# A change to a kernel

A Trainium2 kernel in raw Bass. Each change is traced through the code before it is run; then its result is given, and at the end why.

## The inputs

From the reference program:

~~~python
kernel_name = 'mk_perceiver_d1_seqx_r4_5c6122'
~~~

The reference program's inputs, by name, type and shape:

~~~text
x: float32 [8, 64, 256]
ctx_1024: float32 [8, 1601, 256]
L0_xattn_Wq: float32 [256, 256]
L0_xattn_bq: float32 [256]
L0_xattn_Wk: float32 [256, 256]
L0_xattn_bk: float32 [256]
L0_xattn_Wv: float32 [256, 256]
L0_xattn_bv: float32 [256]
L0_xattn_Wo: float32 [256, 256]
L0_xattn_bo: float32 [256]
L0_attn_key: float32 [4, 512, 256]
L0_attn_value: float32 [4, 512, 256]
L0_attn_in_proj_weight: float32 [768, 256]
L0_attn_out_proj_weight: float32 [256, 256]
L0_ffn_Wg: float32 [256, 8]
L0_ffn_bg: float32 [8]
L0_ffn_W1: float32 [8, 256, 1024]
L0_ffn_b1: float32 [8, 1024]
L0_ffn_W2: float32 [8, 1024, 256]
L0_ffn_b2: float32 [8, 256]
~~~

## The kernel

This version passes the check below. Parts that the changes do not touch are left out, as marked.

~~~python
from contextlib import ExitStack
import concourse.bass as bass
from concourse import mybir
F32 = mybir.dt.float32
F32R = mybir.dt.float32r
BF16 = mybir.dt.bfloat16
ACT = mybir.ActivationFunctionType
ALU = mybir.AluOpType
AX = mybir.AxisListType
P = 128
B, Q, D = 8, 64, 256
S = 1601
H, DK = 16, 16
DC = D // P
HG = P // DK
G = H // HG
PAIRS = HG // 2
TOK = B * Q
TT = TOK // P
KT = -(-S // P)
ROWS = [min(P, S - P * k) for k in range(KT)]
CW = 402
CH = [0, 400, 800, S - CW]
NC = len(CH)
EDGE = [0] + [c + CW for c in CH]
# ... lines 26 to 29 left out
STACK = len(Q_STACK) * DK
E, HID = 8, 1024
HC = HID // P
EPS = 1e-5
SCALE = 0.25
FAR = -1e30
# ... lines 36 to 41 left out
PIECES = 4
PIECE = DC * HID // PIECES
# ... lines 44 to 53 left out
FIRST_SPLIT = {0: [(0, 0), (0, 1)], 1: [(0, 2)], 2: [(0, 3)], 6: [(1, 0)], 8: [(1, 1)], 9: [(1, 2)]}
FIRST_STEPS = 12
LOAD_AT = [1, 3, 9, 12]
SHIFT_AT = KT - 1
# ... lines 58 to 64 stand in the diff
    def __init__(self, before, batch_after, chain, own=True):
        self.before = before
        self.at = {}
        self.ahead = {}
        order = []
        for s in range(STEPS):
            bi, k = divmod(s, KT)
            self.ahead[s], row = step_units(k, own, batch_after > bi, CHAIN_AT.get(s, []) if chain else [])
            self.at[s] = []
            for kind, u in row:
                self.at[s].append((len(order), kind, u))
# ... lines 76 to 82 left out
    def wait_filled(self, eng, sem, n):
        eng.wait_ge(sem, self.before[0] + n + 1)
    def wait_read_act(self, eng, by_act, kind):
        n = next(n for s in range(STEPS) for n, k, _ in self.at[s] if k == kind)
        eng.wait_ge(by_act, self.before[1] + self.counts(n + 1)[1])
    def wait_read_before(self, eng, by_act, s):
        n = sum(len(self.at[j]) for j in range(s))
        eng.wait_ge(by_act, self.before[1] + self.counts(n)[1])
    def wait_free(self, eng, by_act, by_dve, n):
        if n < RING:
            if n == 0 and not (isinstance(self.before[1], int) and self.before[1] == 0):
                eng.wait_ge(by_act, self.before[1])
                eng.wait_ge(by_dve, self.before[2])
            return
        a, d = self.counts(n - RING + 1)[1:]
        if self.by_act[n - RING]:
            eng.wait_ge(by_act, self.before[1] + a)
        else:
            eng.wait_ge(by_dve, self.before[2] + d)
# ... lines 102 to 116 left out
def add(a, b, times=1):
    return tuple(x + times * y for x, y in zip(a, b))
def runs():
# ... lines 120 to 126 left out
        prologue.at[s] = [(len(order) + i, *r) for i, r in enumerate(row)]
        order += [kind for kind, _ in row]
    prologue.by_act = [k in READ_BY_ACT for k in order]
    first = Units(prologue.total(), 2, False)
# ... lines 131 to 134 left out
    last = Units(add(start, middle_total, TT - 2), 1, True)
    tail = Units(add(last.before, last.total()), 0, True, False)
    return prologue, first, middle, last, tail
PROLOGUE, FIRST, MIDDLE, LAST, TAIL = runs()
def perceiver_kernel(nc, x, ctx_t, w_t, wg_t, biases, bo_row, bg_row, w1, b1, w2, b2, eye, masks, causal, out):
    stack = ExitStack()
    with stack:
        def sem(name):
            return stack.enter_context(nc.semaphore(name))
        def sb(name, shape, dt=F32, where=stack):
            return where.enter_context(nc.sbuf_tensor(name, shape, dt))
# ... lines 146 to 149 left out
        zero = sb("zero", [P, 1])
# ... lines 151 to 158 left out
        b1_sb = sb("b1_sb", [P, E, HC])
        b2_sb = sb("b2_sb", [E, D])
        x_all = sb("x_all", [P, TT, D])
        xn2_hi = sb("xn2_hi", [P, DC, TOK], F32R)
        xn2_lo = sb("xn2_lo", [P, DC, TOK], F32R)
# ... lines 164 to 192 left out
        earlier = sb("earlier", [P, E, E])
# ... lines 194 to 196 left out
        with attn:
# ... lines 198 to 208 left out
            probs = sb("probs", [P, 2, G * 512], F32, attn)
            prob_sum = sb("prob_sum", [P, G * 512], F32, attn)
# ... lines 211 to 216 left out
            with pro:
                w_raw = sb("w_raw", [P, 2, DC, D], F32, pro)
                xn_all = sb("xn_all", [P, TT, D], F32, pro)
                xn_all_t = sb("xn_all_t", [P, DC, TOK], F32, pro)
                q_rest = sb("q_rest", [P, B, G, Q], F32, pro)
                q_mid = sb("q_mid", [P, B, G, Q], BF16, pro)
                q_lo = sb("q_lo", [P, B, G, Q], BF16, pro)
            SHARED = -(-5 * TOK * G * 4 // (S * 2))
# ... lines 225 to 236 stand in the diff
            i = c * 2 // NC
            lo = HALVES[i][0]
            return k_parts[i][:, part, g, EDGE[c] - lo:EDGE[c + 1] - lo]
        q_dram = nc.dram_tensor("q_dram", (STACK, HG, B, G * Q), BF16, kind="Internal").ap()
# ... lines 241 to 278 left out
        scores_done = sem("scores_done")
        exp_done = sem("exp_done")
        pv_done = sem("pv_done")
        summed = sem("summed")
        denom_done = sem("denom_done")
# ... lines 284 to 293 left out
        tile_done = sem("tile_done")
        w_in = [sem(f"w_in{i}") for i in range(2)]
        w_hi_done = sem("w_hi_done")
        w_split = sem("w_split")
        h_psum = sem("h_psum")
        h_ready = sem("h_ready")
        h_split = sem("h_split")
        y_chunk = sem("y_chunk")
# ... lines 302 to 309 stand in the diff
            def load(b, c):
                if not (is_first(b) and c < 2):
                    sp.wait_ge(ctx_lo_done, b * NC + c - 1)
                sp.dma_start(ctx_raw[:, c % 2, :, 0:EDGE[c + 1] - EDGE[c]],
                             ctx_t[b, :, :, EDGE[c]:EDGE[c + 1]]).then_inc(ctx_in[c % 2], 16)
            def save_keys(b, i):
                sp.wait_ge(k_lo_done, b * K_UNITS + (i + 1) * K_UNITS // 2)
                if not is_first(b):
                    sp.wait_ge(k_stacked[i], b * 16 * len(K_STACK))
                for part in range(PARTS):
                    sp.dma_start(k_dram[i][part].rearrange("i h g k -> h i (g k)"),
                                 k_parts[i][:, part].rearrange("p g k -> p (g k)")).then_inc(k_saved[i], 16)
            def stack_keys(b, i):
                sp.wait_ge(k_saved[i], (b + 1) * 16 * PARTS)
                rows = k_dram[i].rearrange("r i h g k -> (r i) (h g) k")
                lo, hi = HALVES[i]
                at = 0
                for first, last in K_STACK:
# ... lines 328 to 333 stand in the diff
            sp.dma_start(w_raw[:, :, :, :], w_t[:, 6:8]).then_inc(kv_weights_in, 16)
            sp.dma_start(ident[:, :], eye).then_inc(consts_in, 16)
            load(0, 0)
            sp.dma_start(bias_sb[:, :, :], biases).then_inc(consts_in, 16)
            load(0, 1)
            for dst, src in ((bo_sb[:, :], bo_row), (bg_sb[:, :], bg_row), (wg_sb[:, :, :], wg_t),
                             (b1_sb[:, :, :], b1), (b2_sb[:, :], b2), (causal_sb[:, :], causal)):
                sp.dma_start(dst, src).then_inc(late_in, 16)
            load(0, 2)
            load(0, 3)
            sp.wait_ge(q_split, 1)
            for r, part in enumerate(Q_STACK):
                sp.dma_start(q_dram[r * DK:(r + 1) * DK].rearrange("i h b q -> h i (b q)"),
                             (q_hi, q_mid, q_lo)[part][:, :, :, :].rearrange("p b g q -> p (b g q)")).then_inc(q_saved, 16)
            sp.wait_ge(q_saved, 16 * len(Q_STACK))
# ... lines 349 to 356 left out
            def tile(t, more):
                for s in range(STEPS):
                    bi, k = divmod(s, KT)
                    b = 2 * t + bi
                    if k == 0:
                        if not is_first(b):
                            sp.wait_ge(scores_done, b * KT)
# ... lines 364 to 369 stand in the diff
                        save_keys(b + 1, 1)
                    elif k == 7 and more > bi:
                        sp.wait_ge(scores_done, b * KT + -(-HALVES[0][1] // P))
                        stack_keys(b + 1, 0)
                    if k in LOAD_AT and more == 2:
                        load(b + 2, LOAD_AT.index(k))
            tile(0, 2)
            with sp.Fori(1, TT - 1) as t:
# ... lines 378 to 392 stand in the diff
        def _(pool):
            nc.gpsimd.memset(zero[:, :], 0.0).then_inc(consts_made, 1)
            nc.gpsimd.memset(neg_half[:, :], -0.5).then_inc(exponent_made, 1)
            nc.gpsimd.memset(ones_bf[:, :], 1.0).then_inc(consts_made, 1)
# ... lines 397 to 401 left out
            def inverse_root(n, width=1):
                pool.wait_ge(stats_ready, n)
                nc.gpsimd.tensor_tensor(rstd[:, 0:width], var_eps[:, 0:width], neg_half[:, 0:width],
# ... lines 405 to 420 left out
            pool.wait_ge(kv_weights_split, 2)
            pool.wait_ge(q_saved, 16 * len(Q_STACK))
            nc.gpsimd.memset(k_stack[STACK:STACK + 1, 0:SHARED, :], 1.0).then_inc(ones_row, 1)
            def tile(t, more, chain):
# ... lines 425 to 441 stand in the diff
                        inverse_root(2 * t)
                    if chain and "y2" in CHAIN_AT.get(s, []):
                        inverse_root(2 * t + 1)
            tile(0, 2, False)
            with pool.Fori(1, TT - 1) as t:
                tile(t, 2, True)
            tile(TT - 1, 1, True)
            inverse_root(2 * TT)
            inverse_root(2 * TT + 1)
        @block.scalar
        def _(act):
            def split_hi(b, c):
                act.wait_ge(ctx_in[c % 2], 16 * (2 * b + c // 2 + 1))
                nc.scalar.activation(ctx_hi[:, :, EDGE[c]:EDGE[c + 1]], ctx_raw[:, c % 2, :, 0:EDGE[c + 1] - EDGE[c]],
                                     ACT.Copy).then_inc(ctx_hi_done, 1)
            def middle_parts(units, s, b):
                for n, kind, u in units.at[s]:
                    if kind == "K":
                        c, g = divmod(u, G)
                        act.wait_ge(read_dve, units.before[2] + units.counts(n + 1)[2])
                        nc.scalar.activation(key_part(1, c, g), k_rest[:, u % 2, 0:EDGE[c + 1] - EDGE[c]],
                                             ACT.Copy).then_inc(k_mid_done, 1)
            def unit(units, n, kind, u, t, b, parity):
# ... lines 465 to 468 left out
                if kind == "K":
# ... lines 470 to 472 left out
                    nc.scalar.activation(key_part(0, c, g), src[:, EDGE[c] - CH[c]:CW],
                                         ACT.Identity, bias=bias_sb[:, 1, g:g + 1]).then_inc(k_hi_done, 1)
                elif kind in ("V", "VL"):
                    nc.scalar.activation(v_sb[0:ROWS[u], u * D:u * D + D], src[0:ROWS[u], 0:D],
                                         ACT.Copy).then_inc(read_act, 1)
                elif kind == "X":
                    nc.scalar.activation(q_stack[STACK:STACK + 1, parity, :, u, :],
                                         src[STACK:STACK + 1, :].rearrange("p (h q) -> p h q", h=HG),
                                         ACT.Copy).then_inc(read_act, 1)
                elif kind == "xt1":
                    nc.scalar.activation(xn_t[:, :, :].rearrange("p c n -> p (c n)"), src[:, 0:D],
                                         ACT.Copy).then_inc(read_act, 1)
# ... lines 485 to 489 left out
                elif kind == "v":
                    nc.scalar.activation(v2[:, :], src[:, 0:D], ACT.Copy).then_inc(read_act, 1)
# ... lines 492 to 496 left out
                elif kind == "xt2":
                    nc.scalar.activation(xn_t[:, :, :].rearrange("p c n -> p (c n)"), src[:, 0:D],
                                         ACT.Copy).then_inc(read_act, 1)
# ... lines 500 to 506 left out
                elif kind == "gt":
                    nc.scalar.activation(gates_t[:, :], src[0:E, 0:P], ACT.Copy).then_inc(read_act, 1)
# ... lines 509 to 524 left out
            nc.scalar.activation(xn_all_t[:, :, :], bank[:, 0:DC, :], ACT.Copy).then_inc(xt_ready, 1)
            prepare(0)
            act.wait_ge(q_psum, 1)
            for g in range(G):
                nc.scalar.activation(q_hi[:, :, g, :], bank[:, 2 + g, :].rearrange("p (b q) -> p b q", b=B),
                                     ACT.Identity, bias=bias_sb[:, 0, g:g + 1]).then_inc(q_hi_done, 1)
            act.wait_ge(q_rest_done, G)
# ... lines 532 to 537 stand in the diff
                    b = 2 * t + bi
                    n = b * KT + k
                    act.wait_ge(scores_done, n + 1)
                    if not (is_first(b) and k < 2):
                        act.wait_ge(pv_done, n - 1)
                        act.wait_ge(summed, n - 1)
                    nc.scalar.activation(probs[0:ROWS[k], s % 2, :].rearrange("p (g n) -> p g n", g=G),
# ... lines 545 to 550 stand in the diff
            with act.Fori(1, TT - 1) as t:
# ... lines 552 to 583 stand in the diff
                experts(p, True)
            experts(E // 2 - 1, False)
        @block.vector
        def _(dve):
            links = [0, 0]
            def link(ins):
                links[0] += 1
                ins.then_inc(dve_step, 1)
                dve.wait_ge(dve_step, links[1] + links[0])
            def statistics(src, at=0):
                link(nc.vector.bn_stats(stats[:, at, :], src))
# ... lines 595 to 600 left out
            def split_lo(b, c):
                dve.wait_ge(ctx_hi_done, b * NC + c + 1)
                nc.vector.tensor_tensor(ctx_lo[:, :, EDGE[c]:EDGE[c + 1]], ctx_raw[:, c % 2, :, 0:EDGE[c + 1] - EDGE[c]],
                                        ctx_hi[:, :, EDGE[c]:EDGE[c + 1]].bitcast(F32),
                                        ALU.subtract).then_inc(ctx_lo_done, 1)
            def finish_heads(src, dst, done, freed=None):
                both = src.rearrange("p (w s q) -> p w s q", w=2 * G, s=2)
                link(nc.vector.tensor_scalar(odd[:, :, :], both[:, :, 1, :], mask_sb[:, HG + 1:HG + 2], None, ALU.mult))
                ins = nc.vector.scalar_tensor_tensor(out=own[:, :, :], in0=both[:, :, 0, :], scalar=mask_sb[:, HG:HG + 1],
# ... lines 610 to 612 left out
                else:
                    ins.then_inc(read_dve, 1)
# ... lines 615 to 617 left out
            def on_diagonal(dst, values, done):
                nc.vector.tensor_tensor(dst, ident[:, :].unsqueeze(1).broadcast_to([P, G * PAIRS, P]),
                                        values.unsqueeze(2).broadcast_to([P, G * PAIRS, P]), ALU.mult).then_inc(done, 1)
# ... lines 621 to 688 left out
            def chain_between(units, s, t):
                if "y1" in CHAIN_AT.get(s - 1, []):
                    normalize(xn[:, :], x1[:, :], 2 * t + 2, xn1_ready)
                if "y2" in CHAIN_AT.get(s - 1, []):
                    normalize(xn[:, :], x1[:, :], 2 * t + 3, xn2_ready)
                for bi, after in ((0, "qk"), (1, "st01")):
                    if after in CHAIN_AT.get(s - 1, []):
                        units.wait_read_act(dve, read_act, after)
                        spread_own_queries(bi)
                if "router" in CHAIN_AT.get(s - 1, []):
                    route(units, t)
# ... lines 700 to 704 left out
            for w, hi, lo in ((0, wk_hi, wk_lo), (1, wv_hi, wv_lo)):
                link(nc.vector.tensor_copy(hi[:, :, :], w_raw[:, w]))
                nc.vector.tensor_tensor(lo[:, :, :], w_raw[:, w], hi[:, :, :].bitcast(F32),
                                        ALU.subtract).then_inc(kv_weights_split, 1)
# ... lines 709 to 712 left out
            def low_parts(units, s, b):
                for _, kind, u in units.at[s]:
                    if kind == "K":
                        c, g = divmod(u, G)
                        dve.wait_ge(k_mid_done, b * K_UNITS + u + 1)
                        nc.vector.tensor_tensor(key_part(2, c, g), k_rest[:, u % 2, 0:EDGE[c + 1] - EDGE[c]],
                                                key_part(1, c, g), ALU.subtract).then_inc(k_lo_done, 1)
# ... lines 720 to 732 left out
            for g in range(G):
                dve.wait_ge(q_hi_done, g + 1)
                nc.vector.scalar_tensor_tensor(
                    out=q_rest[:, :, g, :], in0=bank[:, 2 + g, :].rearrange("p (b q) -> p b q", b=B),
                    scalar=bias_sb[:, 0, g:g + 1], in1=q_hi[:, :, g, :], op0=ALU.add,
                    op1=ALU.subtract).then_inc(q_rest_done, 1)
            dve.wait_ge(q_mid_done, 1)
            nc.vector.tensor_tensor(q_lo[:, :, :, :], q_rest[:, :, :, :], q_mid[:, :, :, :], ALU.subtract)\
# ... lines 741 to 743 left out
            dve.wait_ge(late_in, LATE_DMAS * 16)
            nc.vector.tensor_copy(causal_bf[:, :], causal_sb[:, :])
            link(nc.vector.memset(earlier[:, :, :], 0.0))
            for e in range(1, E):
# ... lines 748 to 757 stand in the diff
                        finish_heads(bank[:, O, :], o_t[:, :, at:at + Q], o_ready)
                    if k == SHIFT_AT - 1 and more > bi:
                        n = max(n for j in range(s) for n, kind, _ in units.at[j] if kind == "M")
                        dve.wait_ge(read_dve, units.before[2] + units.counts(n + 1)[2])
                        find_shift()
                    for m, kind, u in units.at[s]:
                        unit(units, m, kind, u, t - 1, b + 1, (bi + 1) % 2)
                    low_parts(units, s, b + 1)
                    if chain:
# ... lines 767 to 772 stand in the diff
                links[0] = start
                links[1] = (t - 1) * TILE_LINKS
                tile(t, MIDDLE(t), 2, True)
            assert links[0] == start + TILE_LINKS, links[0] - start
            links[:] = [start + (TT - 2) * TILE_LINKS, 0]
# ... lines 778 to 817 stand in the diff
            with dve.Fori(1, E // 2 - 1) as p:
                links[0] = start
                links[1] = (p - 1) * per
# ... lines 821 to 828 stand in the diff
                n = 0
                for (a_hi, a_lo), (b_hi, b_lo) in pairs:
                    for lhs, rhs in ((a_hi, b_hi), (a_hi, b_lo), (a_lo, b_hi)):
                        n += 1
                        last = nc.tensor.matmul(dst, lhs, rhs, start=(start and n == 1),
                                                stop=(stop and n == 3 * len(pairs)), **more)
                return last
            def weigh_heads(dst_bank, at, lhs, p_rows, start, stop):
                for g in range(G):
                    for j in range(PAIRS):
                        ins = nc.tensor.matmul(dst_bank[32 * j:32 * j + 32, (at + g) * P:(at + g + 1) * P], lhs(g, j),
# ... lines 840 to 842 left out
            def transposes(dst):
                for c in range(DC):
                    ins = nc.tensor.transpose(dst[:, c * P:c * P + P], xn[:, c * P:c * P + P], ident[:, :])
                return ins
            def unit(units, n, kind, u, t, b, parity):
                dst = bank[:, UNIT + n % RING, :]
                units.wait_free(pe, read_act, read_dve, n)
                if kind == "K":
                    c, g = divmod(u, G)
                    pe.wait_ge(ctx_lo_done, b * NC + c + 1)
                    cols, keys = slice(g * P, g * P + P), slice(CH[c], CH[c] + CW)
                    ins = split_product(dst[:, 0:CW], [((wk_hi[:, d, cols], wk_lo[:, d, cols]),
                                                        (ctx_hi[:, d, keys], ctx_lo[:, d, keys])) for d in range(DC)])
                elif kind == "X":
                    if u == 0:
                        pe.wait_ge(shift_ready, b + 1)
                    ins = nc.tensor.matmul(dst[STACK:P, :], ones_bf[:, 0:P - STACK],
                                           shift[:, u * PAIRS:(u + 1) * PAIRS].rearrange("p j c -> p (j c)"),
                                           start=True, stop=True)
                elif kind in ("V", "VL"):
# ... lines 863 to 866 left out
                    ins = split_product(dst[0:ROWS[u], 0:D], [((ctx_hi[:, d, keys], ctx_lo[:, d, keys]),
                                                               (wv_hi[:, d, :], wv_lo[:, d, :])) for d in range(DC)])
                elif kind == "M":
# ... lines 870 to 874 left out
                    ins = nc.tensor.matmul(dst[:, 0:EDGE[c + 1] - EDGE[c]],
                                           qbd[:, g, 2 * j:2 * j + 2, :].rearrange("p s q -> p (s q)"),
                                           key_part(0, c, g), start=True, stop=True)
                elif kind == "y1":
# ... lines 879 to 881 left out
                    ins = nc.tensor.matmul(dst[:, 0:D], ones_f[0:1, :], bo_all[:, :], start=False, stop=True)
                elif kind == "xt1":
                    pe.wait_ge(xn1_ready, t + 1)
                    ins = transposes(dst)
                elif kind == "qk":
                    units.wait_read_act(pe, read_act, "xt1")
                    for w in range(2):
                        for g in range(G):
                            for c in range(DC):
                                ins = nc.tensor.matmul(dst[:, (w * G + g) * P:(w * G + g + 1) * P],
                                                       w_sb[:, 2 + w, c, g * P:g * P + P], xn_t[:, c, :],
                                                       start=(c == 0), stop=(c == DC - 1))
                elif kind == "v":
                    for c in range(DC):
                        ins = nc.tensor.matmul(dst[:, 0:D], xn_t[:, c, :], w_sb[:, 4, c, :], start=(c == 0),
                                               stop=(c == DC - 1))
                elif kind in ("s0", "s1"):
# ... lines 899 to 901 left out
                    for g in range(G):
                        for j in range(PAIRS):
                            m = g * PAIRS + j
                            ins = nc.tensor.matmul(dst[:, m * Q:m * Q + Q],
                                                   qbd2[:, g, 2 * j:2 * j + 2, :].rearrange("p s q -> p (s q)"),
                                                   k2_t[:, g, bi * Q:bi * Q + Q], start=True, stop=True)
                elif kind.startswith("st"):
                    bi, g = int(kind[2]), int(kind[3])
                    pe.wait_ge(shift2_ready, 2 * t + bi + 1)
                    half = dst[bi * Q:bi * Q + Q, :]
# ... lines 912 to 916 left out
                    ins = nc.tensor.matmul(half, causal_bf[:, :], ident_bf[:, :].unsqueeze(1).broadcast_to([P, PAIRS, P]),
                                           start=False, stop=True)
                elif kind in ("o0", "o1"):
# ... lines 920 to 925 left out
                    ins = weigh_heads(dst, G, lambda g, j: ones_f[rows, 0:32], probs2[rows, :], False, True)
                elif kind == "y2":
                    pe.wait_ge(o2_ready, 2 * (t + 1))
                    for g in range(G):
                        ins = nc.tensor.matmul(dst[:, 0:D], o2_t[:, g, :], w_sb[:, 5, g, :], start=(g == 0),
                                               stop=(g == G - 1))
                elif kind == "xt2":
                    pe.wait_ge(xn2_ready, t + 1)
                    ins = transposes(dst)
                elif kind == "router":
# ... lines 936 to 938 left out
                    ins = nc.tensor.matmul(dst[:, 0:E], ones_f[0:1, :], bg_sb[:, :], start=False, stop=True)
                elif kind == "gt":
                    pe.wait_ge(gates_ready, t + 1)
                    ins = nc.tensor.transpose(dst[0:E, 0:P], gate_tile[:, :], ident[:, :])
                elif kind == "b2":
                    units.wait_read_act(pe, read_act, "gt")
                    ins = nc.tensor.matmul(dst[:, 0:D], gates_t[:, :], b2_sb[:, :], start=True, stop=True)
                ins.then_inc(filled, 1)
            def scores(units, b, bi, k):
# ... lines 948 to 957 left out
                for g in range(G):
                    for h in range(HG):
                        ins = nc.tensor.matmul(bank[0:rows, 2 * buf + g, h * Q:h * Q + Q],
# ... lines 961 to 982 left out
            for t in range(TT):
                for c in range(DC):
                    ins = nc.tensor.transpose(bank[:, c, t * P:t * P + P], xn_all[:, t, c * P:c * P + P], ident[:, :])
            ins.then_inc(xt_psum, 1)
# ... lines 987 to 990 left out
            for g in range(G):
                for c in range(DC):
                    ins = nc.tensor.matmul(bank[:, 2 + g, :], w_sb[:, 0, c, g * P:g * P + P], xn_all_t[:, c, :],
                                           start=(c == 0), stop=(c == DC - 1))
            ins.then_inc(q_psum, 1)
            for c in range(DC):
                ins = nc.tensor.matmul(bank[0:1, O, 0:D], bias_sb[:, 2, c:c + 1], w_sb[:, 1, c, :], start=(c == 0),
                                       stop=(c == DC - 1))
            ins.then_inc(bo_psum, 1)
            for k in range(1, FIRST_STEPS):
                prepare(k)
            def tile(t, units):
                for s in range(STEPS):
# ... lines 1004 to 1015 left out
                    if k == 0 and not is_first(b):
                        weigh(b - 1, (bi + 1) % 2, KT - 1)
                    if k >= 2:
                        weigh(b, bi, k - 1)
                    for n, kind, u in units.at[s]:
# ... lines 1021 to 1023 left out
            pe.wait_ge(late_in, LATE_DMAS * 16)
            tile(0, FIRST)
            with pe.Fori(1, TT - 1) as t:
                tile(t, MIDDLE(t))
# ... lines 1028 to 1074 stand in the diff
    from concourse.bass_utils import run_bass_kernel_spmd
    def t(w):
        w = np.asarray(w)
        return w.T.reshape(DC, P, -1).transpose(1, 0, 2)
    f = {k: np.asarray(v) for k, v in a.items()}
    wi = f["L0_attn_in_proj_weight"]
    ctx = f["ctx_1024"].transpose(0, 2, 1).reshape(B, DC, P, S).transpose(0, 2, 1, 3)
    weights = np.stack([t(f["L0_xattn_Wq"]), t(f["L0_xattn_Wo"]), t(wi[0:D]), t(wi[D:2 * D]), t(wi[2 * D:3 * D]),
                        t(f["L0_attn_out_proj_weight"]), t(f["L0_xattn_Wk"]), t(f["L0_xattn_Wv"])], 1)
    biases = np.stack([f["L0_xattn_" + n].reshape(DC, P).T for n in ("bq", "bk", "bv")], 1)
# ... lines 1085 to 1087 left out
    hidden = np.where(np.arange(Q)[None] > (row % Q)[:, None], np.float32(FAR), np.float32(0))
# ... lines 1089 to 1108 left out
~~~

## The check

Each version is built for the chip and then run in the instruction-level simulator with its race detector on. The run must end, and the outputs must be finite and agree with the reference within bounds. A version can fail by a data race, a semaphore race, a deadlock, NaN or inf, wrong values, a read of memory that it has not written, or a refusal by the build. The simulator fills memory that was never written with NaN and refuses most reads of bytes that still belong to an earlier tile.

## Change 1, to the kernel above

~~~diff
--- before.py
+++ after.py
@@ -58,7 +58,9 @@
 LAST_V_AT = 1
 CHAIN_AT = {3: ["y1"], 5: ["xt1"], 6: ["qk", "v"], 8: ["s0"], 10: ["st00", "st01"], 12: ["s1"], 14: ["st10", "st11"],
             15: ["o0"], 16: ["o1"], 18: ["y2"], 20: ["xt2"], 21: ["router"], 23: ["gt"], 24: ["b2"]}
-SPLIT_W_AT = [10, 12, 14, 15, 16, 18, 20, 21]
+SPLIT_W_AT = [5, 6, 7, 8, 9, 10, 11, 12]
+FIRST_EXPERT_AT = [5, 6, 8, 10, 12, 14, 16, 18]
+HALF = TT // 2
 AFTER_WEIGHING = {"V", "VL"}
 READ_BY_ACT = {"v", "V", "VL", "X", "xt1", "qk", "st00", "st01", "st10", "st11", "xt2", "router", "gt"}
 class Units:
@@ -225,12 +227,15 @@
             k_stack = sb("k_stack", [STACK + 1, HG * G, S], BF16, attn)
         moe = ExitStack()
         with moe:
-            raw_sb = [sb(f"raw_sb{i}", [P, 2, DC * HID], F32, moe) for i in range(2)]
-            w_hi = [sb(f"w_hi{i}", [P, 2, DC * HID], F32R, moe) for i in range(2)]
-            w_lo = [sb(f"w_lo{i}", [P, 2, DC * HID], F32R, moe) for i in range(2)]
+            raw_0 = sb("raw_0", [P, 2, DC * HID], F32, moe)
+            w_hi_0 = sb("w_hi_0", [P, 2, DC * HID], F32R, moe)
+            w_lo_0 = sb("w_lo_0", [P, 2, DC * HID], F32R, moe)
             h_raw = sb("h_raw", [P, 2, TOK], F32, moe)
             h_hi = sb("h_hi", [P, 4, TOK], F32R, moe)
             h_lo = sb("h_lo", [P, 4, TOK], F32R, moe)
+            raw_sb = [raw_0, sb("raw_1", [P, 2, DC * HID], F32, moe)]
+            w_hi = [w_hi_0, sb("w_hi_1", [P, 2, DC * HID], F32R, moe)]
+            w_lo = [w_lo_0, sb("w_lo_1", [P, 2, DC * HID], F32R, moe)]
         bank = stack.enter_context(nc.psum_tensor("bank", [P, 8, 512], F32))
         UNIT, O = 4, 7
         def key_part(part, c, g):
@@ -302,8 +307,22 @@
         y_taken = sem("y_taken")
         stored = sem("stored")
         block = stack.enter_context(nc.Block())
+        def chunk_of_all(e, c):
+            return (e + 1) * HC + c
         def is_first(b):
             return isinstance(b, int) and b == 0
+        def sum_probabilities(engine, eng, b, k, s):
+            n = b * KT + k
+            eng.wait_ge(exp_done, n + 1)
+            if k == 0:
+                if not is_first(b):
+                    eng.wait_ge(denom_done, b)
+                acc = zero[:, 0:1].broadcast_to([P, G * 512])
+            else:
+                eng.wait_ge(summed, n)
+                acc = prob_sum[0:ROWS[k], :]
+            engine.tensor_tensor(prob_sum[0:ROWS[k], :], probs[0:ROWS[k], s % 2, :], acc[0:ROWS[k]],
+                                 ALU.add).then_inc(summed, 1)
         @block.sync
         def _(sp):
             sp.dma_start(x_all[:, :, :], x).then_inc(x_in, 16)
@@ -328,6 +347,9 @@
                     sp.dma_start(k_stack[at:at + (last - first) * DK, :, lo:hi],
                                  rows[first * DK:last * DK]).then_inc(k_stacked[i], 16)
                     at += (last - first) * DK
+            def load_expert(e, i):
+                sp.dma_start(raw_sb[i][:, 0], w1[e]).then_inc(w_in[i], 16)
+                sp.dma_start(raw_sb[i][:, 1], w2[e]).then_inc(w_in[i], 16)
             def stack_queries(b, parity):
                 sp.dma_start(q_stack[0:STACK, parity].rearrange("p h g q -> p h (g q)"),
                              q_dram[:, :, bass.ds(b, 1), :].rearrange("p h b q -> p h (b q)")).then_inc(q_stacked, 16)
@@ -364,6 +386,9 @@
                         stack_keys(b, 1)
                         if more > bi:
                             stack_queries(b + 1, (bi + 1) % 2)
+                    elif k == LAST_V_AT + 1 and more == bi == 1:
+                        sp.wait_ge(scores_done, b * KT + k + 1)
+                        load_expert(0, 0)
                     elif k == 2 and more > bi:
                         save_keys(b + 1, 0)
                     elif k == 5 and more > bi:
@@ -378,15 +403,12 @@
                 tile(t, 2)
             tile(TT - 1, 1)
             sp.wait_ge(denom_done, B)
-            for e in range(2):
-                sp.dma_start(raw_sb[e][:, 0], w1[e]).then_inc(w_in[e], 16)
-                sp.dma_start(raw_sb[e][:, 1], w2[e]).then_inc(w_in[e], 16)
+            load_expert(1, 1)
             with sp.Fori(1, E // 2) as p:
                 for i in range(2):
                     sp.wait_ge(w_split, (2 * p + i - 1) * 2 * PIECES)
-                    sp.dma_start(raw_sb[i][:, 0], w1[2 * p + i]).then_inc(w_in[i], 16)
-                    sp.dma_start(raw_sb[i][:, 1], w2[2 * p + i]).then_inc(w_in[i], 16)
-            sp.wait_ge(y_taken, E)
+                    load_expert(2 * p + i, i)
+            sp.wait_ge(y_taken, E + 1)
             sp.dma_start(out, x_all[:, :, :]).then_inc(stored, 16)
             sp.wait_ge(stored, 16)
         @block.gpsimd
@@ -425,17 +447,8 @@
                 for s in range(STEPS):
                     bi, k = divmod(s, KT)
                     b = 2 * t + bi
-                    n = b * KT + k
-                    pool.wait_ge(exp_done, n + 1)
-                    if k == 0:
-                        if not is_first(b):
-                            pool.wait_ge(denom_done, b)
-                        acc = zero[:, 0:1].broadcast_to([P, G * 512])
-                    else:
-                        pool.wait_ge(summed, n)
-                        acc = prob_sum[0:ROWS[k], :]
-                    nc.gpsimd.tensor_tensor(prob_sum[0:ROWS[k], :], probs[0:ROWS[k], s % 2, :], acc[0:ROWS[k]],
-                                            ALU.add).then_inc(summed, 1)
+                    if not more == bi == 1:
+                        sum_probabilities(nc.gpsimd, pool, b, k, s)
                     if k == 0 and more > bi:
                         spread_queries(b + 1)
                     if chain and "y1" in CHAIN_AT.get(s, []):
@@ -532,6 +545,19 @@
             nc.scalar.activation(q_mid[:, :, :, :], q_rest[:, :, :, :], ACT.Copy).then_inc(q_mid_done, 1)
             for k in range(1, FIRST_STEPS):
                 prepare(k)
+            def split_w(i, count, j):
+                w, part = divmod(j, PIECES)
+                if j == 0:
+                    act.wait_ge(w_in[i], count)
+                at = slice(part * PIECE, part * PIECE + PIECE)
+                nc.scalar.activation(w_hi[i][:, w, at], raw_sb[i][:, w, at], ACT.Copy).then_inc(w_hi_done, 1)
+            def gelu(e, c, n, width, wait):
+                act.wait_ge(h_psum, n + 1)
+                if wait:
+                    act.wait_ge(h_split, n - 1)
+                nc.scalar.activation(h_raw[:, c % 2, 0:width], bank[:, c % 4 if width == TOK else c % 2, 0:width],
+                                     ACT.Gelu, bias=b1_sb[:, bass.ds(e, 1), c:c + 1].rearrange("p a b -> p (a b)"))\
+                    .then_inc(h_ready, 1)
             def tile(t, units, more):
                 for s in range(STEPS):
                     bi, k = divmod(s, KT)
@@ -545,6 +571,8 @@
                                          bank[0:ROWS[k], 2 * (s % 2):2 * (s % 2) + 2, :], ACT.Exp,
                                          scale=SCALE).then_inc(exp_done, 1)
                     step(units, s, t - 1, b + 1, (bi + 1) % 2)
+                    if more == bi == 1 and k in SPLIT_W_AT:
+                        split_w(0, 32, SPLIT_W_AT.index(k))
                     if k in SPLIT_AT and (more == 2 or more > bi and SPLIT_AT[k][0] == 1):
                         split_hi(b + SPLIT_AT[k][0], SPLIT_AT[k][1])
             tile(0, FIRST, 2)
@@ -552,32 +580,20 @@
                 tile(t, MIDDLE(t), 2)
             tile(TT - 1, LAST, 1)
             act.wait_ge(late_in, LATE_DMAS * 16)
-            def split_w(i, count, j):
-                w, part = divmod(j, PIECES)
-                if j == 0:
-                    act.wait_ge(w_in[i], count)
-                at = slice(part * PIECE, part * PIECE + PIECE)
-                nc.scalar.activation(w_hi[i][:, w, at], raw_sb[i][:, w, at], ACT.Copy).then_inc(w_hi_done, 1)
             for s in range(STEPS):
-                if s in SPLIT_W_AT:
-                    act.wait_ge(denom_done, B)
-                    split_w(0, 32, SPLIT_W_AT.index(s))
                 for m, kind, u in TAIL.at[s]:
                     unit(TAIL, m, kind, u, TT - 1, B, 0)
+                if s in FIRST_EXPERT_AT:
+                    c = FIRST_EXPERT_AT.index(s)
+                    gelu(0, c, c, HALF * P, c >= 2)
             def experts(p, more):
                 for i in range(2):
                     e = 2 * p + i
                     for c in range(HC):
-                        n = e * HC + c
-                        act.wait_ge(h_psum, n + 1)
-                        if not (is_first(p) and i == 0 and c < 2):
-                            act.wait_ge(h_split, n - 1)
-                        nc.scalar.activation(h_raw[:, c % 2, :], bank[:, c % 4, :], ACT.Gelu,
-                                             bias=b1_sb[:, bass.ds(e, 1), c:c + 1].rearrange("p a b -> p (a b)"))\
-                            .then_inc(h_ready, 1)
+                        gelu(e, c, chunk_of_all(e, c), HALF * P if is_first(p) and i == 0 else TOK, True)
                         if i == 0 or more:
                             if c == PIECES and not (is_first(p) and i == 0):
-                                act.wait_ge(y_chunk, e * HC)
+                                act.wait_ge(y_chunk, chunk_of_all(e, 0))
                             split_w((i + 1) % 2, 32 * (p + 1 + i), c)
             experts(0, True)
             with act.Fori(1, E // 2 - 1) as p:
@@ -748,10 +764,18 @@
                 nc.vector.memset(earlier[:, e, 0:e], 1.0)
             dve.wait_ge(bo_psum, 1)
             link(nc.vector.tensor_tensor(bo_all[:, :], bank[0:1, O, 0:D], bo_sb[:, :], ALU.add))
+            def split_w(i, n, j):
+                w, part = divmod(j, PIECES)
+                at = slice(part * PIECE, part * PIECE + PIECE)
+                dve.wait_ge(w_hi_done, n + 1)
+                nc.vector.tensor_tensor(w_lo[i][:, w, at], raw_sb[i][:, w, at], w_hi[i][:, w, at].bitcast(F32),
+                                        ALU.subtract).then_inc(w_split, 1)
             def tile(t, units, more, chain):
                 for s in range(STEPS):
                     bi, k = divmod(s, KT)
                     b = 2 * t + bi
+                    if more == bi == 1:
+                        sum_probabilities(nc.vector, dve, b, k, s)
                     if k == 1 and not is_first(b):
                         dve.wait_ge(denom_done, b)
                         at = (bi + 1) % 2 * Q
@@ -767,6 +791,8 @@
                         chain_between(units, s, t - 1)
                     if k in SPLIT_AT and (more == 2 or more > bi and SPLIT_AT[k][0] == 1):
                         split_lo(b + SPLIT_AT[k][0], SPLIT_AT[k][1])
+                    if more == bi == 1 and k in SPLIT_W_AT:
+                        split_w(0, SPLIT_W_AT.index(k), SPLIT_W_AT.index(k))
             tile(0, FIRST, 2, False)
             start = links[0]
             with dve.Fori(1, TT - 1) as t:
@@ -778,40 +804,40 @@
             tile(TT - 1, LAST, 1, True)
             dve.wait_ge(denom_done, B)
             finish_heads(bank[:, O, :], o_t[:, :, Q:2 * Q], o_ready)
-            def split_w(i, n, j):
-                w, part = divmod(j, PIECES)
-                at = slice(part * PIECE, part * PIECE + PIECE)
-                dve.wait_ge(w_hi_done, n + 1)
-                nc.vector.tensor_tensor(w_lo[i][:, w, at], raw_sb[i][:, w, at], w_hi[i][:, w, at].bitcast(F32),
-                                        ALU.subtract).then_inc(w_split, 1)
-            def gated_sum(e, i):
-                for t in range(TT):
+            def gated_sum(e, first, last, at):
+                for t in range(first, last):
                     ins = nc.vector.scalar_tensor_tensor(
-                        out=x_all[:, t, :], in0=bank[:, 4 + 2 * i + t // 2, (t % 2) * D:(t % 2) * D + D],
+                        out=x_all[:, t, :], in0=bank[:, at + t // 2, (t % 2) * D:(t % 2) * D + D],
                         scalar=gates[:, t, bass.ds(e, 1)], in1=x_all[:, t, :], op0=ALU.mult, op1=ALU.add)
                 ins.then_inc(y_taken, 1)
+            def split_h(c, n, width, wait):
+                dve.wait_ge(h_ready, n + 1)
+                if wait:
+                    dve.wait_ge(y_chunk, n - 3)
+                link(nc.vector.tensor_copy(h_hi[:, c % 4, 0:width], h_raw[:, c % 2, 0:width]))
+                nc.vector.tensor_tensor(h_lo[:, c % 4, 0:width], h_raw[:, c % 2, 0:width],
+                                        h_hi[:, c % 4, 0:width].bitcast(F32), ALU.subtract).then_inc(h_split, 1)
             for s in range(STEPS):
-                if s in SPLIT_W_AT:
-                    split_w(0, SPLIT_W_AT.index(s), SPLIT_W_AT.index(s))
-                chain_between(TAIL, s, TT - 1)
                 for m, kind, u in TAIL.at[s]:
                     unit(TAIL, m, kind, u, TT - 1, B, 0)
+                chain_between(TAIL, s, TT - 1)
+                if s in FIRST_EXPERT_AT:
+                    c = FIRST_EXPERT_AT.index(s)
+                    split_h(c, c, HALF * P, c >= 4)
+                elif s == FIRST_EXPERT_AT[-1] + 3:
+                    dve.wait_ge(y_chunk, HC)
+                    gated_sum(0, 0, HALF, 3)
             def experts(p, more):
                 for i in range(2):
                     e = 2 * p + i
+                    half = is_first(p) and i == 0
                     for c in range(HC):
-                        n = e * HC + c
-                        dve.wait_ge(h_ready, n + 1)
-                        if not (is_first(p) and i == 0 and c < 4):
-                            dve.wait_ge(y_chunk, n - 3)
-                        link(nc.vector.tensor_copy(h_hi[:, c % 4, :], h_raw[:, c % 2, :]))
-                        nc.vector.tensor_tensor(h_lo[:, c % 4, :], h_raw[:, c % 2, :], h_hi[:, c % 4, :].bitcast(F32),
-                                                ALU.subtract).then_inc(h_split, 1)
+                        split_h(c, chunk_of_all(e, c), HALF * P if half else TOK, True)
                         if i == 0 or more:
                             split_w((i + 1) % 2, (e + 1) * 2 * PIECES + c, c)
-                        if c == 2 and not (is_first(p) and i == 0):
-                            dve.wait_ge(y_chunk, e * HC)
-                            gated_sum(e - 1, (i + 1) % 2)
+                        if c == 2 and not half:
+                            dve.wait_ge(y_chunk, chunk_of_all(e, 0))
+                            gated_sum(e - 1, HALF if is_first(p) else 0, TT, 4 + 2 * ((i + 1) % 2))
             experts(0, True)
             start = links[0]
             per = 2 * HC
@@ -821,8 +847,8 @@
                 experts(p, True)
             links[:] = [start + (E // 2 - 2) * per, 0]
             experts(E // 2 - 1, False)
-            dve.wait_ge(y_chunk, E * HC)
-            gated_sum(E - 1, 1)
+            dve.wait_ge(y_chunk, chunk_of_all(E, 0))
+            gated_sum(E - 1, 0, TT, 6)
         @block.tensor
         def _(pe):
             def split_product(dst, pairs, start=True, stop=True, **more):
@@ -1028,47 +1054,63 @@
             tile(TT - 1, LAST)
             weigh(B - 1, 1, KT - 1)
             denominators(B - 1)
+            def hidden(i, c, n, at, first, last):
+                w = [w_hi[i][:, 0, :].rearrange("p (d n) -> p d n", d=DC), w_lo[i][:, 0, :].rearrange("p (d n) -> p d n", d=DC)]
+                cols, toks = slice(c * P, c * P + P), slice(first * P, last * P)
+                split_product(bank[:, at, 0:(last - first) * P],
+                              [((w[0][:, d, cols], w[1][:, d, cols]), (xn2_hi[:, d, toks], xn2_lo[:, d, toks]))
+                               for d in range(DC)]).then_inc(h_psum, 1)
+            def output(i, c, n, at, first, last):
+                pe.wait_ge(h_split, n + 1)
+                cols = slice(c * D, c * D + D)
+                for t in range(first, last):
+                    toks = slice((t - first) * P, (t - first) * P + P)
+                    ins = split_product(bank[:, at + t // 2, (t % 2) * D:(t % 2) * D + D],
+                                        [((h_hi[:, c % 4, toks], h_lo[:, c % 4, toks]), (w_hi[i][:, 1, cols], w_lo[i][:, 1, cols]))],
+                                        start=(c == 0 and t % 2 == 0), stop=(c == HC - 1), skip_group_check=True)
+                ins.then_inc(y_chunk, 1)
+            pe.wait_ge(w_split, 2 * PIECES)
+            pe.wait_ge(tile_done, HALF)
             for s in range(STEPS):
                 for n, kind, u in TAIL.at[s]:
                     unit(TAIL, n, kind, u, TT - 1, B, 0)
-            def hidden(e, i, c):
-                n = e * HC + c
-                if not (isinstance(e, int) and e == 0 and c < 4):
-                    pe.wait_ge(h_ready, n - 3)
-                w = [w_hi[i][:, 0, :].rearrange("p (d n) -> p d n", d=DC), w_lo[i][:, 0, :].rearrange("p (d n) -> p d n", d=DC)]
-                cols = slice(c * P, c * P + P)
-                split_product(bank[:, c % 4, :], [((w[0][:, d, cols], w[1][:, d, cols]), (xn2_hi[:, d, :], xn2_lo[:, d, :]))
-                                                  for d in range(DC)]).then_inc(h_psum, 1)
-            def output(n, i, c):
-                pe.wait_ge(h_split, n + 1)
-                cols = slice(c * D, c * D + D)
-                for t in range(TT):
-                    toks = slice(t * P, t * P + P)
-                    ins = split_product(bank[:, 4 + 2 * i + t // 2, (t % 2) * D:(t % 2) * D + D],
-                                        [((h_hi[:, c % 4, toks], h_lo[:, c % 4, toks]), (w_hi[i][:, 1, cols], w_lo[i][:, 1, cols]))],
-                                        start=(c == 0 and t % 2 == 0), stop=(c == HC - 1), skip_group_check=True)
-                ins.then_inc(y_chunk, 1)
+                if s in FIRST_EXPERT_AT:
+                    c = FIRST_EXPERT_AT.index(s)
+                    if c >= 2:
+                        pe.wait_ge(h_ready, c - 1)
+                    hidden(0, c, c, c % 2, 0, HALF)
+                    if c > 0:
+                        output(0, c - 1, c - 1, 3, 0, HALF)
+                elif s == FIRST_EXPERT_AT[-1] + 1:
+                    output(0, HC - 1, HC - 1, 3, 0, HALF)
             pe.wait_ge(tile_done, TT)
+            pe.wait_ge(h_ready, HC)
+            pe.wait_ge(y_taken, 1)
             def experts(p):
                 for i in range(2):
                     e = 2 * p + i
+                    half = is_first(p) and i == 0
                     for c in range(HC):
-                        if c == 0:
+                        n = chunk_of_all(e, c)
+                        if c == 0 and not half:
                             pe.wait_ge(w_split, e * 2 * PIECES + PIECES)
-                        hidden(e, i, c)
+                        if not half or c >= 2:
+                            pe.wait_ge(h_ready, n - 1 if half else n - 3)
+                        hidden(i, c, n, c % 2 if half else c % 4, HALF if half else 0, TT)
                         if c >= 2:
-                            if c == 2:
+                            if c == 2 and not half:
                                 pe.wait_ge(w_split, e * 2 * PIECES + 2 * PIECES)
-                            if c == 2 and not (is_first(p)):
-                                pe.wait_ge(y_taken, e - 1)
-                            output(e * HC + c - 2, i, c - 2)
-                        elif not (is_first(p) and i == 0):
-                            output(e * HC + c - 2, (i + 1) % 2, HC + c - 2)
+                            if c == 2 and not is_first(p):
+                                pe.wait_ge(y_taken, e)
+                            output(i, c - 2, n - 2, 4 + 2 * i, HALF if half else 0, TT)
+                        elif not half:
+                            output((i + 1) % 2, HC + c - 2, n - 2, 4 + 2 * ((i + 1) % 2),
+                                   HALF if is_first(p) else 0, TT)
             experts(0)
             with pe.Fori(1, E // 2) as p:
                 experts(p)
             for c in (HC - 2, HC - 1):
-                output((E - 1) * HC + c, 1, c)
+                output(1, c, chunk_of_all(E - 1, c), 6, 0, TT)
 def kernel(**a):
     import numpy as np
     import concourse.bacc as bacc
~~~

### Trace

1. Hunks in order.
- `SPLIT_W_AT` becomes 5..12; `FIRST_EXPERT_AT` and `HALF` (= 2) are new.
- The moe buffers are reordered: raw_0, w_hi_0, w_lo_0 first, then h_raw, h_hi, h_lo, then set 1.
- `chunk_of_all` and `sum_probabilities` are new.
- SP loads expert 0 into raw_0 at step k=2 of the last batch, and the end waits `y_taken` for E + 1.
- Pool drops the last batch's sums; DVE takes them.
- ACT and DVE split expert 0's weights in the last batch.
- The tail runs expert 0 on tokens 0..255: hidden in banks 0 and 1, output in bank 3.
- `experts(0)` with i=0 runs tokens 256..511: hidden in banks `c % 2`, output in bank 5.
- h_psum, h_ready, h_split and y_chunk counts move up by 8.

2. Space overlay: set 0 is three tiles of 2 * 2048 * 4 = 16384 bytes, so bytes 0..49151 of the moe region. That region reuses the attention buffers' bytes. SP waits `scores_done, b * KT + k + 1` with k=2 before `load_expert(0, 0)`, which covers PE work issued before that score. Which attention tiles lie in those bytes (lines 198 to 208), and where scores stand in PE's step (lines 1004 to 1015), are left out. The printed lines neither close this nor show a failure. ACT's `split_w` at k=5 waits w_in[0] at 32, so it follows the load, and DVE's follows w_hi_done.

3. Does `k == LAST_V_AT + 1 and more == bi == 1` hide the branch `k == 2 and more > bi`? Both ask k=2, but more=1 and bi=1 makes the second false, and the first is false elsewhere. No branch is lost.

4. DVE sums: at b=7, k=0 it waits exp_done 92 and denom_done 7, takes `zero` broadcast, and increments summed to 92. At k=1 it waits summed 92, its own increment, so the prob_sum read-after-write has a semaphore. At k=12 it reaches 104. ACT's overwrite of probs waits `summed, n - 1`, whichever engine increments. Both inputs are fp32 in SBUF from partition 0, legal for VectorE. Could DVE's earlier wait on denom_done lock PE? DVE has by then finished every unit of step 12 or earlier, and step 13 has no chain unit. PE's `denominators` call lies in left-out lines; no cycle shows in the printed ones.

5. Tail, first half. PE waits w_split 8 and tile_done 2. Chunk c=0 at s=5 goes to bank 0, c=1 at s=6 to bank 1, c=2 at s=8 to bank 0 after `h_ready, c - 1` = 1, so gelu 0 has read it. c=7 at s=18 waits h_ready 6, so gelu 5 has read bank 1. Output goes to bank 3, away from unit banks 4 to 6. h_raw is guarded by h_split n - 1, h_hi by y_chunk n - 3: at c=4 that is 1, from the output issued at s=6. The last output is at s=19, and DVE's sum at s=21 waits y_chunk 8. This part closes.

6. DVE's tail now runs units before `chain_between(s)`, which acts on step s - 1. The listed dependants (y1 at 3 to xt1 at 5, qk at 6 to s0 at 8, st01 at 10 to s1 at 12, y2 at 18 to xt2 at 20, router at 21 to gt at 23) leave a step in between, so the swap starves no unit.

7. Second half, `experts(0)`, i=0, n = 8 + c. PE first waits h_ready 8 and y_taken 1. For c ≥ 2 it waits `n - 1 if half`: c=2 waits 9, so gelu of chunk 8, the last user of bank 0, is done. c=7 (n=15) waits 14: chunk 13, last in bank 1, is read. Outputs use bank 4 + t // 2 = 5 for t = 2, 3, and start is true at t=2. `gated_sum(0, HALF, TT, 4)` reads the same bank 5.

8. Transition to expert 1: are two-bank and four-bank rotations joined correctly? At e=1, c=0, `half` is false, n = 16. The lines are `pe.wait_ge(w_split, e * 2 * PIECES + PIECES)` = 12, `pe.wait_ge(h_ready, n - 1 if half else n - 3)` = 13, then hidden into bank `c % 4` = 0. The last writer of bank 0 was chunk 14 (e=0, c=6, bank 6 % 2 = 0). Its reader is the gelu with `c % 4 if width == TOK else c % 2` = 0, which makes h_ready 15. A wait for 13 covers only chunks up to 12.

9. Does anything else order gelu 14 before that matmul? PE's preceding work is hidden 15 (h_ready 14) and output 13, which waits `h_split, n + 1` = 14, covering chunk 13. w_split 12 needs only DVE's split at c=3 (8 + 4). y_taken is skipped for the first p, and `output` of chunk 14, with h_split 15, is issued after hidden 16. So no wait reaches h_ready 15. PE writes columns 0..511 of bank 0 while ACT may still be reading columns 0..255 there.

10. The next chunk repeats it: c=1, n=17, waits h_ready 14; output 14 has waited h_split 15. Bank 1 holds chunk 15, whose gelu gives h_ready 16, so this write is also unordered. From c=2 on, banks 2 and 3 were untouched by the second pass, and bank 3 was released by y_taken 1. At c=4 the wait is 17, right for bank 0. The n - 3 distance therefore fits only after expert 1 has filled four banks.

11. Weight reuse: ACT overwrites w_hi[0] part 0 at e=1 after h_psum 17, past all of expert 0's hidden work, and the w2 half after y_chunk 16. Later y_taken counts: at p=1, e=2, PE waits 2, the tail's sum plus the one at e=1, covering expert 0's outputs. The end total is 2 + 7 = 9 = E + 1. These hold.

12. Forecast: the unordered pair on bank 0 between ACT's gelu of chunk 14 and PE's hidden matmul of chunk 16, followed by the like pair on bank 1, is a write after read that no semaphore covers. The PSUM page of the Trainium skill says the hardware does not arbitrate two engines on one bank and quadrant, so that pair is a collision as well. The overlay in step 2 stays undecided but would, if wrong, most likely be a race too. The expected failure is a data race.

Verdict before the run: it fails with a data race (chance of passing: 6 in 100).

### Result

The version failed with a data race.

~~~text
PsumBankConflict: PSUM bank conflict (core 0): PE WRITE(bank) and the earlier Activation READ(bank) both use PSUM bank 0, partitions 0-31, and nothing orders them: the earlier instruction is Activation instruction #465 and engine PE is only synchronized with Activation instructions through #463.
Prior Instruction I-1849 : ACT Activation wait:S[h_split]>=13 out=[dt.float32@h_raw_set:[[1024, 128], [1, 256]]] in=[dt.float32@bank_set:[[4096, 128], [1, 256]], dt.float32@b1_sb_set+6:[[64, 128], [1, 1]], 1, 0] func=ActivationFunctionType.Gelu  update:S[h_ready]++1
Current Instruction I-8707 :  PE Matmult wait:S[h_ready]>=13 out=[dt.float32@bank_set:[[4096, 128], [1, 512]]] in=[dt.float32r@xn2_hi_set:[[1024, 128], [1, 512]], dt.float32r@w_hi_1_set:[[4096, 128], [1, 128]]] start_tensor_calc=True stop_tensor_calc=False tile_size=(128, 128) tile_position=(0, 0) 
~~~

## Trying a fix

Steps 8 and 9 found this: PE's `S[h_ready]>=13` is chunk 16's wait, Activation's `S[h_split]>=13` is on gelu 14 (#465), and #463 is gelu 13. The repair tried here waits for 15, and for chunk 17 on bank 1 (step 10) for 16: `n - 1` at both.

~~~diff
--- before.py
+++ after.py
@@ -1096,5 +1096,5 @@
                             pe.wait_ge(w_split, e * 2 * PIECES + PIECES)
                         if not half or c >= 2:
-                            pe.wait_ge(h_ready, n - 1 if half else n - 3)
+                            pe.wait_ge(h_ready, n - 1 if half or is_first(p) and c < 2 else n - 3)
                         hidden(i, c, n, c % 2 if half else c % 4, HALF if half else 0, TT)
                         if c >= 2:
~~~

Chunk 16 now follows gelu 14 and chunk 17 follows gelu 15, so banks 0 and 1 are free. Both gelus need only hidden products and outputs that PE issued earlier, so no cycle arises. Chunks 18 and 19 take idle banks 2 and 3; `n - 3` fits from chunk 20 on, and the loop is unchanged. The remaining risk is a later fault that the stop hid, in the second-half sums or the left-out lines. Chance of passing: 88 in 100.

The patched version passed the check.

The run confirms that the wait of 15 frees bank 0 and that no fault shows after it in the simulator; the patched version was not run on a chip. The patch cures the fault. The wait of 16 for bank 1 rests on the code, as no run tested it alone. Given up is the overlap of chunk 16's matmuls with gelu 14, and of chunk 17's with gelu 15. Gelu 13 was already finished before chunk 16, by the waits of hidden 15 and output 13.

## Why change 1 failed

The deciding rule comes from the code: a wait of n - 3 reaches the last reader of a bank only if the bank was last used four or more chunks earlier. Before the change every chunk used `bank[:, c % 4, :]`, so n - 3 covered the bank's last reader, also from one expert to the next.

A run on a chip can go wrong: the Trainium skill's PSUM page says that such an overlap raises `PSUM_COLLISION`, and bank 0 could be overwritten before it is read. How often is not known from these runs.

The trace in hindsight. Steps 8 and 9 decided it, and they hold: no other wait on PE reaches the needed count. The message shows the pair and the wait; the needed count follows from the code. The bank 1 pair in step 10 is real by the code but was not reported, since the check stopped first; the patched version orders it too. Step 2's overlay rested on left-out lines; the patched version leaves those lines unchanged and passed, so the simulator found nothing there, which settles nothing for the chip. Step 4's view of `denominators` also rested on left-out lines; the failing run got past that point without a deadlock.

To carry over. When two phases rotate through PSUM banks differently, recompute at the join which chunk last used each bank, and check that this wait or another one before the write reaches that chunk's reader.
